# Tensor-engine schedule of the second layer's block loop: score and value products issued in column groups

A Trainium2 kernel in raw Bass, reviewed for correctness before it was run.

## The reference

~~~python
import numpy as np
import jax
import jax.numpy as jnp
def _softmax(x, axis=-1):
    return jax.nn.softmax(x, axis=axis)
def _gelu(x):
    return jax.nn.gelu(x, approximate=True)
def _silu(x):
    return jax.nn.silu(x)
def _sigmoid(x):
    return jax.nn.sigmoid(x)
def _layernorm(x, axis=-1, eps=1e-05):
    m = jnp.mean(x, axis=axis, keepdims=True)
    v = jnp.var(x, axis=axis, keepdims=True)
    return (x - m) / jnp.sqrt(v + eps)
def _scatter_add(tgt, idx, src, axis=0):
    return tgt.at[idx].add(src)
def _segment_sum(src, seg, n):
    return jax.ops.segment_sum(src, seg, n)
kernel_name = 'mk_gnn_resnorm_d2_gnn_r16_cf1a6d'
def setup_inputs(seed: int=0):
    np.random.seed(seed)
    _w = jnp.asarray
    def _rec_inputs():
        import jax
        import jax.numpy as jnp
        _gk = jax.random.key(seed)
        x = -0.000202 + 1 * jax.random.normal(jax.random.fold_in(_gk, 1), (6250, 128), jnp.float32)
        src = jax.random.randint(jax.random.fold_in(_gk, 2), (200000,), 0, 6250, jnp.int32)
        dst = jax.random.randint(jax.random.fold_in(_gk, 3), (200000,), 0, 6250, jnp.int32)
        _o = jnp.argsort(dst, stable=True)
        src = src[_o]
        dst = dst[_o]
        edge_type_8 = jax.random.randint(jax.random.fold_in(_gk, 13), (200000,), 0, 8, jnp.int32)
        node_type_4 = jax.random.randint(jax.random.fold_in(_gk, 14), (6250,), 0, 4, jnp.int32)
        return (x, src, dst, edge_type_8, node_type_4)
    x, src, dst, edge_type_8, node_type_4 = _rec_inputs()
    def _L0_gnn_setup():
        import jax, jax.numpy as jnp
        import numpy as np
        N_NODES = 3125
        N_EDGES = 37500
        D = 128
        key = jax.random.key(seed)
        k1, k2, k3, k4, k5 = jax.random.split(key, 5)
        x = jax.random.normal(k1, (N_NODES, D), dtype=jnp.float32)
        W = jax.random.normal(k2, (D, 2 * D), dtype=jnp.float32) * (1.0 / np.sqrt(2 * D))
        b = jax.random.normal(k3, (D,), dtype=jnp.float32) * 0.01
        src = jax.random.randint(k4, (N_EDGES,), 0, N_NODES, dtype=jnp.int32)
        dst = jax.random.randint(k5, (N_EDGES,), 0, N_NODES, dtype=jnp.int32)
        return {'x': x, 'W': W, 'b': b, 'src': src, 'dst': dst}
    _L0_gnn_all = _L0_gnn_setup()
    _L0_gnn_in = {k: v for k, v in _L0_gnn_all.items() if k in ('W', 'b')}
    del _L0_gnn_all
    def _L1_gnn_setup():
        import jax, jax.numpy as jnp
        import numpy as np
        import math
        HIDDEN = 128
        N_NODES = 3125
        N_EDGES = 50000
        N_NTYPES = 4
        N_ETYPES = 8
        def _type_matmul(h, W, types):
            out = jnp.zeros_like(h)
            for t in range(W.shape[0]):
                out = out + jnp.where((types == t)[:, None], h @ W[t], 0.0)
            return out
        def _sparse_softmax(scores, indices, n_segments):
            seg_max = jnp.maximum(jax.ops.segment_max(scores, indices, num_segments=n_segments), -1000000000.0)
            exp_s = jnp.exp(scores - seg_max[indices])
            seg_sum = jax.ops.segment_sum(exp_s, indices, num_segments=n_segments)
            return exp_s / (seg_sum[indices] + 1e-10)
        key = jax.random.key(seed)
        ks = jax.random.split(key, 10)
        x = jax.random.normal(ks[0], (N_NODES, HIDDEN), dtype=jnp.float32)
        edge_index = jax.random.randint(ks[1], (2, N_EDGES), 0, N_NODES, dtype=jnp.int64 if jax.config.read('jax_enable_x64') else jnp.int32)
        edge_type = jax.random.randint(ks[2], (N_EDGES,), 0, N_ETYPES, dtype=jnp.int32)
        node_type = jax.random.randint(ks[3], (N_NODES,), 0, N_NTYPES, dtype=jnp.int32)
        W_Q = jax.random.normal(ks[4], (N_NTYPES, HIDDEN, HIDDEN), dtype=jnp.float32) * 0.02
        W_K = jax.random.normal(ks[5], (N_NTYPES, HIDDEN, HIDDEN), dtype=jnp.float32) * 0.02
        W_V = jax.random.normal(ks[6], (N_NTYPES, HIDDEN, HIDDEN), dtype=jnp.float32) * 0.02
        W_edge = jax.random.normal(ks[7], (N_ETYPES, HIDDEN, HIDDEN), dtype=jnp.float32) * 0.02
        mu = jnp.ones((N_ETYPES,), dtype=jnp.float32)
        return {'x': x, 'edge_index': edge_index, 'edge_type': edge_type, 'node_type': node_type, 'W_Q': W_Q, 'W_K': W_K, 'W_V': W_V, 'W_edge': W_edge, 'mu': mu}
    _L1_gnn_all = _L1_gnn_setup()
    _L1_gnn_in = {k: v for k, v in _L1_gnn_all.items() if k in ('W_Q', 'W_K', 'W_V', 'W_edge', 'mu')}
    del _L1_gnn_all
    return {'x': x, 'src': src, 'dst': dst, 'edge_type_8': edge_type_8, 'node_type_4': node_type_4, 'L0_gnn_W': _L0_gnn_in['W'], 'L0_gnn_b': _L0_gnn_in['b'], 'L1_gnn_W_Q': _L1_gnn_in['W_Q'], 'L1_gnn_W_K': _L1_gnn_in['W_K'], 'L1_gnn_W_V': _L1_gnn_in['W_V'], 'L1_gnn_W_edge': _L1_gnn_in['W_edge'], 'L1_gnn_mu': _L1_gnn_in['mu']}
def reference(x, src, dst, edge_type_8, node_type_4, L0_gnn_W, L0_gnn_b, L1_gnn_W_Q, L1_gnn_W_K, L1_gnn_W_V, L1_gnn_W_edge, L1_gnn_mu):
    import jax
    import jax.numpy as jnp
    def _L0_gnn_ref(x, W, b, src, dst):
        import jax, jax.numpy as jnp
        import numpy as np
        N_NODES = 3125
        N_EDGES = 37500
        D = 128
        N = x.shape[0]
        neigh_sum = jax.ops.segment_sum(x[src], dst, num_segments=N)
        deg = jax.ops.segment_sum(jnp.ones_like(src, dtype=x.dtype), dst, num_segments=N)
        mean = neigh_sum / jnp.maximum(deg, 1.0)[:, None]
        neigh_agg = jnp.where(deg[:, None] > 0, mean, x)
        h = jnp.concatenate([x, neigh_agg], axis=-1)
        return jax.nn.relu(h @ W.T + b)
    def _L1_gnn_ref(x, edge_index, edge_type, node_type, W_Q, W_K, W_V, W_edge, mu):
        import jax, jax.numpy as jnp
        import numpy as np
        import math
        HIDDEN = 128
        N_NODES = 3125
        N_EDGES = 50000
        N_NTYPES = 4
        N_ETYPES = 8
        def _type_matmul(h, W, types):
            out = jnp.zeros_like(h)
            for t in range(W.shape[0]):
                out = out + jnp.where((types == t)[:, None], h @ W[t], 0.0)
            return out
        def _sparse_softmax(scores, indices, n_segments):
            seg_max = jnp.maximum(jax.ops.segment_max(scores, indices, num_segments=n_segments), -1000000000.0)
            exp_s = jnp.exp(scores - seg_max[indices])
            seg_sum = jax.ops.segment_sum(exp_s, indices, num_segments=n_segments)
            return exp_s / (seg_sum[indices] + 1e-10)
        N, d = x.shape
        scale = math.sqrt(d)
        src, dst = (edge_index[0], edge_index[1])
        Q = _type_matmul(x, W_Q, node_type)
        K = _type_matmul(x, W_K, node_type)
        V = _type_matmul(x, W_V, node_type)
        q_dst = Q[dst]
        k_src = K[src]
        k_t = _type_matmul(k_src, W_edge, edge_type)
        scores = jnp.sum(q_dst * k_t, axis=-1) / scale
        scores = scores * mu[edge_type]
        attn = _sparse_softmax(scores, dst, N)
        weighted_v = V[src] * attn[:, None]
        out = jax.ops.segment_sum(weighted_v, dst, num_segments=N)
        return out
    edge_index = jnp.stack([src, dst])
    x = _layernorm(x + _L0_gnn_ref(x, L0_gnn_W, L0_gnn_b, src, dst), axis=-1)
    x = _layernorm(x + _L1_gnn_ref(x, edge_index, edge_type_8, node_type_4, L1_gnn_W_Q, L1_gnn_W_K, L1_gnn_W_V, L1_gnn_W_edge, L1_gnn_mu), axis=-1)
    return x
_drawn_inputs = setup_inputs
def setup_inputs(seed=0):
    import zlib
    import numpy as np
    out = dict(_drawn_inputs(seed))
    spreads = {'L1_gnn_mu': (1.0, 0.6)}
    factors = {'L0_gnn_b': 8.0, 'L1_gnn_W_Q': 8.0, 'L1_gnn_W_K': 8.0, 'L1_gnn_W_edge': 8.0}
    for name, (base, spread) in spreads.items():
        noise = np.random.default_rng([zlib.crc32(name.encode()), seed]).standard_normal(out[name].shape)
        drawn = base * np.exp(spread * noise) if base else spread * noise
        out[name] = jnp.asarray(drawn.astype(out[name].dtype))
    for name, factor in factors.items():
        out[name] = (out[name] * factor).astype(out[name].dtype)
    return out
~~~

## The kernel before

This version passed the check below.

Parts that the change does not touch are left out, as marked.

~~~python
from collections import namedtuple
from contextlib import ExitStack
import concourse.bass as bass
from concourse import mybir
ALU = mybir.AluOpType
ACT = mybir.ActivationFunctionType
AX = mybir.AxisListType.X
F32 = mybir.dt.float32
BF16 = mybir.dt.bfloat16
I32 = mybir.dt.int32
U32 = mybir.dt.uint32
P = 128
RUN = 8
COLS = 2 * RUN
BLOCK = COLS * P
WIN = 64
EDGE = WIN // 2
NW = 7
GCOLS = 18
HALF = 7
PERIOD = 2 * HALF + GCOLS
HOT_RING = 9
BATCH = 3
SLOTS1 = 3
NEG = -2.0 ** 100
FAR_PLACE = 2.0 ** 14
NONE = 1.0e9
LN_EPS = 1e-5
SUM_EPS = 1e-10
Block = namedtuple("Block", "b par u fill")
Tile = namedtuple("Tile", "t k turn")
def gnn_kernel(nc, x, src, dst, etype, ntype, w0, b0, wq, wk, wv, we, mu, out):
    N, D = x.shape
    E = src.shape[0]
    NT = wq.shape[0]
    ET = we.shape[0]
    assert D == P and NT * D == 512 and ET * D == 1024
    TILES = -(-N // P)
    LAST = N - (TILES - 1) * P
    NPAD = TILES * P
    NBLK = -(-E // BLOCK)
    EDGE_COLS = NBLK * COLS
# ... lines 43 to 45 left out
    NCOLS = -(-E // P)
    CBLKS = -(-NCOLS // P)
    CFULL = E // P
    CTAIL = E - CFULL * P
    NAT = CBLKS * P
    NGR = NAT // PERIOD
    SLOTS = GCOLS * NW
    KEYS = TILES * NW
    KEY_W = KEYS + KEYS % 2
    BATCHES = GCOLS // BATCH
    MID = KEYS // 2
    TW = 3 * D + 2
    assert (NCOLS - 1) % PERIOD >= 2 * HALF
    ND = TILES
    RUNS = 3
    AWAY = 1.0e6
    FAR_TILE = 125
    FAR_TILES = N // FAR_TILE
    COPY = 50
    GEN_PAIRS = (TILES + 1) // 2
    FAR_RUNS = NAT // 2
    LOOPS = (TILES - 3) // 2
    assert TILES * PERIOD >= NCOLS and NBLK == 2 * TILES and TILES % 2 == 1 and CFULL // P == CBLKS - 1 and CTAIL > 0
    assert FAR_TILES * FAR_TILE == N and N % COPY == 0 and NPAD + FAR_TILE <= ROWS1 and COPY <= P - EDGE
    SCALE = float(D) ** -0.5
    with ExitStack() as ctx:
        def sb(name, shape, dt=F32):
            return ctx.enter_context(nc.sbuf_tensor(name, shape, dt))
        def sem(name):
            return ctx.enter_context(nc.semaphore(name))
        table = nc.dram_tensor("kv_table", (NPAD * ET, 2 * D), F32, kind="Internal").ap()
        table_rows = table.rearrange("(n e) c -> n (e c)", e=ET)
        x1_dram = nc.dram_tensor("x1_rows", (ROWS1, D), F32, kind="Internal").ap()
        typed_dram = nc.dram_tensor("x1_typed", (D, NT, ROWS1), F32, kind="Internal").ap()
        digit_dram = nc.dram_tensor("digit_rows", (3, NBLK * BLOCK), BF16, kind="Internal").ap()
        part_dram = nc.dram_tensor("x_part_rows", (NPAD, TW), BF16, kind="Internal").ap()
        y_dram = nc.dram_tensor("y_all", (2 * ROWS1, D), F32, kind="Internal").ap()
        SUMS = TILES * TW // 2 + TILES % 2 + HOT_RING * (KEY_W + P) // 2 + 2 * (D + 1) + 4 * P
# ... lines 84 to 92 left out
        work = sb("work", [P, 2 * NAT + 2 * NT * D])
        ring = sb("ring", [P, 4 * COLS * 2 * D])
        stage = sb("stage", [P, 2], U32)
        identf = sb("identf", [P, P])
# ... lines 97 to 159 left out
        by_window = lambda t: t.rearrange("p (t w) -> p t w", w=WIN)
        keep = SLOTS1 * COLS * 2 * D
        ring_part, ring_high = parts(ring, [0], keep), parts(ring, [keep + NT * D], 4 * COLS * 2 * D)
        wq_s = by_type(ring[:, keep:keep + NT * D])
        wk_s, wv_s = (by_type(ring_part(NT * D)) for _ in range(2))
# ... lines 165 to 198 left out
        later_part = parts(sums, [0], SUMS)
        slot_flat = [ring[:, u * COLS * 2 * D:(u + 1) * COLS * 2 * D] for u in range(SLOTS1)]
        kv_ring = [t.rearrange("p (j c) -> p j c", c=2 * D) for t in slot_flat]
        prob = later_part(COLS * P).rearrange("p (j w) -> p j w", w=P)
        moves = [later_part(BLOCK // 2).bitcast(BF16) for _ in range(2)]
        state = later_part(D + 1)
# ... lines 205 to 208 left out
        far_typed = by_type(later_part(NT * D))
        far_part = parts(prob.rearrange("p j w -> p (j w)"), [0], COLS * P)
        far_rows = far_part(4 * D).rearrange("p (j c) -> p j c", c=2 * D)
        far_away, far_probT = (far_part(2 * P).rearrange("p (j n) -> p j n", n=P) for _ in range(2))
# ... lines 213 to 218 left out
        quads = [ctx.enter_context(nc.psum_tensor(f"banks{i}", [P, 4, 512], F32)) for i in range(2)]
# ... lines 220 to 222 left out
        L = {n: sem("loaded_" + n) for n in ("src", "dst", "etype", "w0", "weights", "small")}
# ... lines 224 to 299 left out
        keysT_ready = sem("keysT_ready")
        score_ps = sem("score_ps")
        largest_ready = sem("largest_ready")
        max_ready = sem("max_ready")
# ... lines 304 to 306 left out
        probT_ps = sem("probT_ps")
        prob_copied = sem("prob_copied")
        values_ps = sem("values_ps")
        state_ready = sem("state_ready")
        rows_ready = sem("rows_ready")
# ... lines 312 to 370 left out
        CONSTS = 13
        key_j = check_a.bitcast(I32)[:, 0:KEY_W]
        PAIRS = [-(-(TILES - v) // 2) for v in range(2)]
        FILLS0 = -(-NBLK // SLOTS1)
        TABLES = 13
        KEY_BANK = (4, 5, 4, 5)
        PROB_BANK = (6, 4, 5, 6)
        DIGIT_OPS = 9
        DIGIT_STEP = 4
# ... lines 380 to 392 left out
        FRONT_BANK = {TILES - 1: 0, TILES - 2: 4}
# ... lines 394 to 415 left out
        def _(sp):
# ... lines 417 to 538 left out
            for b in range(NBLK):
                sp.wait_ge(score_ps, b + 1)
                if b + 3 <= NBLK:
                    load_typed(b + 3)
# ... lines 543 to 562 left out
        def _(pool):
# ... lines 564 to 639 left out
            for b in range(NBLK):
                if b >= SLOTS1:
                    pool.wait_ge(values_ps, b - SLOTS1 + 1)
                for j in range(min(COLS, NCOLS - b * COLS)):
                    gather(b % SLOTS1, j, key_idx[:, b * COLS + j:b * COLS + j + 1])
        @block.tensor
        def _(pe):
# ... lines 647 to 649 left out
            pe.wait_ge(inside_ready, 1)
            pe.matmul(bank[1][:, 0:1], onesf[:, :], plan[:, 0:1], start=True, stop=True).then_inc(inside_ps, 1)
            pe.sem_inc(pick_ps, HOT_RING)
            pe.sem_inc(slots_ps, 2)
            def tables():
# ... lines 655 to 660 left out
                pe.matmul(bank[3][0:SLOTS, 2 * P:2 * P + NGR], of_slot[:, :],
                          spread_base[:, :, :].rearrange("p b c -> p (b c)"), start=True, stop=True).then_inc(tab_ps, 1)
            def wait_hot(n, q):
                pe.wait_ge(hot_ready, n * BATCHES + (q + 2 * BATCHES + 1))
            def pick(n, c):
# ... lines 666 to 668 left out
                pe.matmul(bank[c % 2][:, 0:KEYS], hot_low[:, c % HOT_RING, :], hot_key[:, c % HOT_RING, 0:KEYS],
                          start=True, stop=True).then_inc(pick_ps, 1)
            def slot_sum(i, h):
                if h == 0:
                    pe.wait_ge(picked_ready, i * GCOLS + (GCOLS + 2))
                    if i == 0:
                        pe.wait_ge(slots_vec, 3)
                mm = pe.matmul(bank[2 + i % 2][0:SLOTS, 0:3 * D + 1], picked[:, i % 2, h, 0:SLOTS], x_parts[:, h, 0:3 * D + 1],
                               start=(h == 0), stop=(h == TILES - 1))
                if h == TILES - 1:
                    mm.then_inc(slots_ps, 1)
            def wait_nodes(i):
                pe.wait_ge(acc_added, added(i) if i > 0 else 1)
            def node_sum(i):
# ... lines 683 to 686 left out
                for o in range(2):
                    mm = pe.matmul(bank[7][:, o * (D + 1):(o + 1) * (D + 1)], slot_hot[i % 2][0:SLOTS, o * P:(o + 1) * P],
                                   slot_rows[i % 2][0:SLOTS, :], start=True, stop=True)
                mm.then_inc(nodes_ps, 1)
            def run_sum(i, h):
                k = 2 * i + h
# ... lines 693 to 696 left out
                for j in range(HALF):
                    mm = pe.matmul(bank[4][:, 0:3 * D + 1], belongs[h][:, j, :], near[k % RUNS][:, j, 0:3 * D + 1],
                                   start=(h == 0 and j == 0), stop=(h == 1 and j == HALF - 1))
                mm.then_inc(runs_ps, 1)
            def transpose_x(tile):
                pe.wait_ge(x_loaded[tile.k], (tile.turn + 1) * 16)
# ... lines 703 to 708 left out
                pe.wait_ge(mean_ready, tile.t + 1)
            def transpose_mean(tile):
                pe.wait_ge(xT_copied, tile.t + 1)
                if tile.t >= TILES - 2:
                    wait_mean(tile)
                pe.transpose(front(tile)[:, P:2 * P], mean_s, identf[:, :]).then_inc(meanT_ps, 1)
            def first_product(tile):
                pe.wait_ge(meanT_copied, tile.t + 1)
                if tile.t == 0:
                    pe.wait_ge(w0_ready, 1)
                at = front(tile)[:, 2 * P:3 * P]
                pe.matmul(at, xT, w0T[:, 0, :], start=True, stop=False)
                pe.matmul(at, meanT, w0T[:, 1, :], start=False, stop=True).then_inc(h_ps, 1)
            def wait_low_copied(tile):
                pe.wait_ge(kw_low, tile.t + 1)
            def wait_high_copied(tile):
                pe.wait_ge(kw_high, tile.t + 1)
            def transpose_typed(tile):
                pe.wait_ge(x1_ready, tile.t + 1)
                if tile.t >= TILES - 3:
                    wait_low_copied(tile)
                pe.transpose(bank[6][:, 0:P], x1_tile[tile.k], identf[:, :]).then_inc(x1T_ps, 1)
            def project_keys(tile, sums):
                pe.wait_ge(typedT_ready, tile.t + 1)
                if tile.t >= TILES - 3:
                    pe.wait_ge(acc_added, sums)
                    wait_high_copied(tile)
                for t in range(NT):
                    mm = pe.matmul(bank[7][:, 0:P], wk_s[:, t, :], x1_typedT[:, t, :], start=(t == 0), stop=(t == NT - 1))
                mm.then_inc(k_ps, 1)
            def project_values(tile):
                for t in range(NT):
                    mm = pe.matmul(bank[5][:, 0:P], x1_typedT[:, t, :], wv_s[:, t, :], start=(t == 0), stop=(t == NT - 1))
                mm.then_inc(v_ps, 1)
            def low_keys(tile):
                pe.wait_ge(kT_ready, tile.t + 1)
                if tile.t == 0:
                    pe.wait_ge(weights_ready, ET)
                pe.matmul(bank[6], kT, we_s[:, 0:4, :], start=True, stop=True).then_inc(low_ps, 1)
            def high_keys(tile):
                pe.matmul(bank[7], kT, we_s[:, 4:8, :], start=True, stop=True).then_inc(high_ps, 1)
            PICK_AT = [-(-c * TILES // GCOLS) for c in range(GCOLS)]
            RUN_AT = (2, 23)
            HOT_AT = [PICK_AT[q * BATCH] - 1 for q in range(1, BATCHES)]
            def l0(i, late, early):
                for h in range(TILES):
                    if i + 1 < ND and h in PICK_AT:
                        pick(i + 1, PICK_AT.index(h))
                    if h == RUN_AT[0]:
                        run_sum(i, 0)
                    if h == 6 and i > 0:
                        node_sum(i - 1)
                    if late:
                        if h == 9:
                            transpose_typed(late)
                        if h == 16:
                            project_keys(late, added(i))
                        if h == 18:
                            project_values(late)
                        if h == 27:
                            low_keys(late)
                        if h == 30:
                            high_keys(late)
                    if h == RUN_AT[1]:
                        run_sum(i, 1)
                    if early:
                        if h == 30:
                            transpose_x(early)
                        if h == 36:
                            transpose_mean(early)
                        if h == 42:
                            first_product(early)
                    if i > 0 and h == 1:
                        pe.wait_ge(runs_vec, 3 * i)
                    if i > 0 and h == 4:
                        wait_nodes(i - 1)
                    if i >= 4 and h == 5:
                        pe.wait_ge(kw_high, i - 2)
                    if late and h == 7:
                        wait_low_copied(late)
                    if late and h == 13:
                        pe.wait_ge(acc_added, added(i))
                    if late and h == 14:
                        wait_high_copied(late)
                    if h == 20:
                        pe.wait_ge(belongs_ready, 2 * i + 2)
                    if early and h == 29:
                        pe.wait_ge(v_spread, early.t + 1)
                    if early and h == 34:
                        wait_mean(early)
                    if i + 1 < ND and h in HOT_AT:
                        wait_hot(i + 1, HOT_AT.index(h) + 1)
                    if i + 1 < ND and h == 44:
                        pe.wait_ge(slots_vec, 3 * i + 6)
                    if i + 1 < ND and h == 46:
                        pe.wait_ge(belongs_ready, 2 * i + 3)
                    if i + 2 < ND and h == TILES - 1:
                        wait_hot(i + 2, 0)
                    slot_sum(i, h)
            def finish_and_begin(old, new):
                transpose_typed(old)
                transpose_mean(new)
                project_keys(old, added(ND))
                project_values(old)
                first_product(new)
                low_keys(old)
                high_keys(old)
            def late_part(tile):
                transpose_typed(tile)
                project_keys(tile, added(ND))
                project_values(tile)
                low_keys(tile)
                high_keys(tile)
            tables()
            cols, pairs = general_start(pe)
            pe.wait_ge(tab_copied, TABLES)
            pe.wait_ge(L["w0"], 16)
            for k in range(2):
                tr = pe.transpose(bank[6][:, k * P:(k + 1) * P], w0_s[:, k * D:(k + 1) * D], identf[:, :])
            tr.then_inc(w0_ps, 1)
            for c in range(GCOLS):
                pick(0, c)
            with pe.Fori(0, cols) as c:
                gate(pe, gen_loaded, c * 16 + 16)
                with pe.Fori(0, pairs) as t:
                    gate(pe, gen_hot_ready, c * GEN_PAIRS + t + 1)
                    for o in range(2):
                        mm = pe.matmul(bank[4][:, o * (D + 1):(o + 1) * (D + 1)], gen_hot[:, o * P:(o + 1) * P],
                                       gen_rows[:, :], start=True, stop=True)
                    mm.then_inc(gen_ps, 1)
            pe.wait_ge(x_low, 2 * (TILES // 7))
            sweep(l0)
            transpose_x(tile(TILES - 2))
            node_sum(ND - 1)
            finish_and_begin(tile(TILES - 3), tile(TILES - 2))
            transpose_x(tile(TILES - 1))
            finish_and_begin(tile(TILES - 2), tile(TILES - 1))
            late_part(tile(TILES - 1))
            pe.wait_ge(keys_nat, 1)
            pe.wait_ge(picked_ready, ND * GCOLS + 2)
            pe.wait_ge(slots_vec, ND * 3 + 6)
            for b in range(CBLKS):
                tr = pe.transpose(bank[b // 4][:, b % 4 * P:b % 4 * P + P], key_f[:, b * P:(b + 1) * P], identf[:, :])
                if b % 4 == 3 or b == CBLKS - 1:
                    tr.then_inc(keys_ps, 1)
            def mask(k):
                pe.wait_ge(moves_loaded[k.par], 16 * (k.b // 2 + 1))
                for q in range(4):
                    pe.matmul(bank[q], places[:, :], moves[k.par][0:4, q * 512:(q + 1) * 512], start=True, stop=False,
                              skip_group_check=True)
            def score(k):
                for g in range(4):
                    if g == 0:
                        pe.wait_ge(queries_ready, k.b + 2)
                    elif g == 1 and k.b + 2 <= NBLK:
                        wait_window(k.b + 2)
                    elif g >= 2:
                        pe.wait_ge(keysT_ready, k.b * 4 + g + 1)
                    mm = pe.matmul(bank[g], queries[:, :], keysT[:, g, :], start=False, stop=True, skip_group_check=True)
                mm.then_inc(score_ps, 1)
            def transpose_keys(k, half):
                for g in range(2 * half, 2 * half + 2):
                    if g % 2 == 0:
                        rows_of = min(RUN, NCOLS - k.b * COLS - half * RUN)
                        if half == 1 and k.b > 0:
                            pe.wait_ge(prob_copied, k.b * 4 - 1)
                        pe.wait_ge(l1_rows[2 * k.u + half], (k.fill * RUN + rows_of) * 16)
                    for j in range(4):
                        tr = pe.transpose(bank[KEY_BANK[g]][:, j * P:(j + 1) * P], kv_ring[k.u][:, g * 4 + j, 0:D],
                                          identf[:, :])
                    tr.then_inc(keysT_ps, 1)
            def transpose_prob(k, ahead):
                for g in range(4):
                    if g == 0:
                        pe.wait_ge(prob_ready, k.b + 1)
                    elif g < 3 and ahead:
                        pe.wait_ge(keysT_ready, (k.b + 1) * 4 + g)
                    elif g == 3:
                        pe.wait_ge(prob_copied, k.b * 4 + 1)
                    for j in range(4):
                        at = (g * 4 + j) * P
                        tr = pe.transpose(bank[PROB_BANK[g]][:, j * P:(j + 1) * P], probT[:, at:at + P], identf[:, :])
                    tr.then_inc(probT_ps, 1)
            def wait_prob(k):
                pe.wait_ge(prob_copied, k.b * 4 + 4)
            def values(k):
                for j in range(COLS):
                    mm = pe.matmul(bank[7][:, 0:D], prob[:, j, :], kv_ring[k.u][:, j, D:2 * D],
                                   start=(j == 0), stop=(j == COLS - 1))
                mm.then_inc(values_ps, 1)
            def wait_window(w):
                pe.wait_ge(typed_loaded[w % 2], 16 * (w // 2 + 1))
            def project_window(w):
                at = (2 + w % 2) * WIN
                for t in range(NT):
                    mm = pe.matmul(bank[7][:, at:at + WIN], wq_s[:, t, :], typed_rows[w % 2][:, t, :], start=(t == 0),
                                   stop=(t == NT - 1))
                mm.then_inc(queries_ps, 1)
            def far_begin(i):
                gate(pe, far_loaded, i * 32 + 32)
                for t in range(NT):
                    mm = pe.matmul(bank[7][:, P:2 * P], wq_s[:, t, :], far_typed[:, t, :], start=(t == 0), stop=(t == NT - 1))
                mm.then_inc(far_q_ps, 1)
                gate(pe, far_q_ready, i + 1)
            def far(it, c):
                gate(pe, far_gathered, it * 32 + 32)
                for j in range(2):
                    tr = pe.transpose(bank[4][:, j * P:(j + 1) * P], far_rows[:, j, 0:D], identf[:, :])
                tr.then_inc(far_keys_ps, 1)
                gate(pe, far_hot_ready, it + 1)
                for j in range(2):
                    pe.matmul(bank[5 + j][:, 0:P], far_away[:, j, :], far_neg[:, :], start=True, stop=False,
                              skip_group_check=True)
                gate(pe, far_keys_ready, it + 1)
                for j in range(2):
                    mm = pe.matmul(bank[5 + j][:, 0:P], far_q, far_kT[:, j * P:(j + 1) * P], start=False, stop=True,
                                   skip_group_check=True)
                mm.then_inc(far_score_ps, 1)
                gate(pe, far_prob_ready, it + 1)
                for j in range(2):
                    tr = pe.transpose(bank[4][:, (2 + j) * P:(3 + j) * P], far_prob[:, j * P:(j + 1) * P], identf[:, :])
                tr.then_inc(far_probT_ps, 1)
                gate(pe, far_probT_ready, it + 1)
                for j in range(2):
                    mm = pe.matmul(bank[7][:, 0:D], far_probT[:, j, :], far_rows[:, j, D:2 * D], start=(j == 0), stop=(j == 1))
                mm.then_inc(far_values_ps, 1)
            pe.wait_ge(far_init, 1)
            far_sweep(pe, far_begin, far, lambda i: None)
            pe.wait_ge(keys_ready, 4)
            pe.wait_ge(places_ready, 2)
            pe.wait_ge(l1_init, 1)
            pe.wait_ge(far_over, 1)
            for w in range(2):
                wait_window(w)
                project_window(w)
            transpose_keys(blk(0), 0)
            for n in range(NBLK + 1):
                old, new, older = blk(n), blk(n + 1), blk(n - 1)
                if old:
                    if n == 0:
                        pe.wait_ge(keysT_ready, 2)
                    transpose_keys(old, 1)
                    mask(old)
                    score(old)
                if older:
                    wait_prob(older)
                if old and n + 2 <= NBLK:
                    project_window(n + 2)
                if older:
                    values(older)
                if new:
                    transpose_keys(new, 0)
                if old:
                    transpose_prob(old, 1 if new else 0)
        @block.scalar
        def _(act):
            for c in range(2):
                load_nat(act, c)
            def split(c, at, s):
                act.activation(x_parts[:, 7 * c:7 * c + 7, at:at + D], x_nat[:, 7 * c:7 * c + 7, :], ACT.Copy).then_inc(s, 1)
            last = TILES // 7
            for c in range(last + 1):
                if c < last:
                    act.wait_ge(x_part_loaded[c], 16 if c < last - 1 else 32)
                    split(c, 0, x_high)
                if c > 0:
                    act.wait_ge(x_rest, 2 * c - 1)
                    split(c - 1, D + 1, x_low)
                    act.wait_ge(x_rest, 2 * c)
                    split(c - 1, 2 * D + 1, x_low)
            act.wait_ge(consts_ready, CONSTS)
            act.wait_ge(x_low, 2 * last)
            act.activation(acc_flat, zeros[:, 0:1].broadcast_to([P, (TILES + 1) * (D + 1)]), ACT.Copy).then_inc(acc_ready, 1)
            act.sem_inc(picked_ready, 2)
            act.sem_inc(kw_high, 1)
            def tables():
                act.wait_ge(tab_ps, 1)
                for b in range(CBLKS // 4):
                    at = slice(b * 512, (b + 1) * 512)
                    act.activation(by_period(col_keys[:, 0, at])[:, :, 2 * HALF:], by_period(bank[b])[:, :, 2 * HALF:], ACT.Copy
                                   ).then_inc(tab_copied, 1)
                    act.activation(by_period(col_ids[:, at].bitcast(I32))[:, :, 0:2 * HALF], by_period(bank[b])[:, :, 0:2 * HALF],
                                   ACT.Copy).then_inc(tab_copied, 1)
                    act.activation(col_keys[:, 1, at], bank[4 + b], ACT.Copy).then_inc(tab_copied, 1)
            def take(n, c, par):
                act.wait_ge(pick_ps, n * GCOLS + (HOT_RING + c + 1))
                act.activation(picked[:, par, :, c * NW:(c + 1) * NW],
                               bank[c % 2][:, 0:KEYS].rearrange("p (h w) -> p h w", w=NW), ACT.Copy).then_inc(picked_ready, 1)
            def copy_x(tile):
                act.wait_ge(xT_ps, tile.t + 1)
                act.activation(xT, front(tile)[:, 0:P], ACT.Copy).then_inc(xT_copied, 1)
            def copy_mean(tile):
                act.wait_ge(meanT_ps, tile.t + 1)
                act.activation(meanT, front(tile)[:, P:2 * P], ACT.Copy).then_inc(meanT_copied, 1)
            def deviation(tile):
                act.wait_ge(var_ready, tile.t + 1)
                act.activation(rstd[:, :], aggr[:, 1:2], ACT.Sqrt, bias=eps_col[:, 0:1]).then_inc(std_ready, 1)
            def copy_key(tile):
                act.wait_ge(k_ps, tile.t + 1)
                act.activation(kT, bank[7][:, 0:P], ACT.Copy).then_inc(kT_ready, 1)
            def copy_projected(tile):
                act.wait_ge(v_ps, tile.t + 1)
                wait_row(act, tile)
                act.activation(kv_of(tile)[:, :, D:2 * D], bank[5][:, 0:P].unsqueeze(1).broadcast_to([P, ET, D]), ACT.Copy
                               ).then_inc(v_spread, 1)
            def copy_high(tile):
                act.wait_ge(high_ps, tile.t + 1)
                act.activation(kv_of(tile)[:, 4:8, 0:D], by_type(bank[7]), ACT.Copy).then_inc(kw_high, 1)
            def l0(i, late, early):
                for c in range(GCOLS):
                    if i + 1 < ND:
                        if c == 0:
                            act.wait_ge(slots_ps, i + 2)
                        take(i + 1, c, (i + 1) % 2)
                    if late and c == 5:
                        copy_key(late)
                    if late and c == 7:
                        copy_projected(late)
                    if late and c == 11:
                        copy_high(late)
                    if early and c == 11:
                        copy_x(early)
                    if early and c == 13:
                        copy_mean(early)
                    if early and c == 16:
                        deviation(early)
            def late_part(tile):
                copy_key(tile)
                copy_projected(tile)
                copy_high(tile)
            act.sem_inc(v_spread, 1)
            def finish_and_begin(old, new):
                copy_mean(new)
                copy_key(old)
                copy_projected(old)
                deviation(new)
                copy_high(old)
            tables()
            act.wait_ge(w0_ps, 1)
            act.activation(w0T[:, :, :], by_type(bank[6][:, 0:2 * P]), ACT.Copy).then_inc(w0_ready, 1)
            for c in range(GCOLS):
                take(0, c, 0)
            sweep(l0)
            copy_x(tile(TILES - 2))
            finish_and_begin(tile(TILES - 3), tile(TILES - 2))
            copy_x(tile(TILES - 1))
            finish_and_begin(tile(TILES - 2), tile(TILES - 1))
            late_part(tile(TILES - 1))
            for q in range(4):
                act.wait_ge(keys_ps, q + 1)
                at = slice(q * 512, min(NAT, (q + 1) * 512))
                act.activation(key_idx[:, at].bitcast(I32), bank[q][:, 0:at.stop - at.start], ACT.Copy).then_inc(keys_ready, 1)
            def exponent(k):
                act.wait_ge(max_ready, k.b + 1)
                act.activation(probT, scores, ACT.Exp, bias=negmax[:, k.par:k.par + 1],
                               accum_out=part_sum[:, k.par:k.par + 1]).then_inc(prob_ready, 1)
                act.activation(corr[:, k.par:k.par + 1], floor2[:, k.par, 1:2], ACT.Exp, scale=-1.0,
                               bias=negmax[:, k.par:k.par + 1]).then_inc(corr_ready, 1)
            def copy_keys(k, half):
                for g in range(2 * half, 2 * half + 2):
                    act.wait_ge(keysT_ps, k.b * 4 + g + 1)
                    act.activation(keysT[:, g, :], bank[KEY_BANK[g]], ACT.Copy).then_inc(keysT_ready, 1)
            def y_deviation(n):
                act.wait_ge(y_var, n + 1)
                act.activation(rstd[:, :], aggr[:, 1:2], ACT.Sqrt, bias=eps_col[:, 0:1]).then_inc(y_std, 1)
            def far(it, c):
                gate(act, far_keys_ps, it + 1)
                act.activation(far_kT, bank[4][:, 0:2 * P], ACT.Copy).then_inc(far_keys_ready, 1)
                gate(act, far_max_ready, it + 1)
                act.activation(far_prob.rearrange("p (j n) -> p j n", n=P), far_scores, ACT.Exp, bias=far_new, accum_out=far_sum)
                act.activation(far_corr, far_old, ACT.Exp, scale=-1.0, bias=far_new).then_inc(far_prob_ready, 1)
                gate(act, far_probT_ps, it + 1)
                act.activation(far_probT, bank[4][:, 2 * P:4 * P].rearrange("p (j n) -> p j n", n=P), ACT.Copy
                               ).then_inc(far_probT_ready, 1)
            def far_end(i):
                gate(act, far_var, i + 1)
                act.activation(far_rstd, aggr[:, 1:2], ACT.Sqrt, bias=eps_col[:, 0:1]).then_inc(far_std, 1)
            def far_begin(i):
                gate(act, far_q_ps, i + 1)
                act.activation(far_q, bank[7][:, P:2 * P], ACT.Copy).then_inc(far_q_ready, 1)
            far_sweep(act, far_begin, far, far_end)
            copy_keys(blk(0), 0)
            for n in range(NBLK + 1):
                old, new, older = blk(n), blk(n + 1), blk(n - 1)
                if old:
                    copy_keys(old, 1)
                    exponent(old)
                if new:
                    copy_keys(new, 0)
                if older and older.b % 2 == 1:
                    y_deviation(older.b // 2)
            y_deviation(PAIRS1 - 1)
        @block.vector
        def _(dve):
            steps = [0]
            def setup(ins):
                steps[0] += 1
                ins.then_inc(setup_vec, 1)
                dve.wait_ge(setup_vec, steps[0])
            blks = lambda t: t.rearrange("p (b e) -> p b e", e=P)
            along = lambda t: t.unsqueeze(2).broadcast_to([P, CBLKS, P])
            dve.wait_ge(consts_ready, CONSTS)
            dve.tensor_copy(iota_k[:, :], key_j)
            dve.tensor_copy(iota_n[:, :], small_i[:, 0:P])
            dve.tensor_copy(iota_s[:, :], small_i[:, :])
# ... lines 1114 to 1252 left out
            TV = 7
# ... lines 1254 to 1294 left out
            def digit_op(k):
                dve.wait_ge(*((digit_vec, k) if k else (keys_nat, 1)))
                X, Y, Z = (digits[:, i, :] for i in range(3))
# ... lines 1298 to 1409 left out
            def maximum(k):
                dve.wait_ge(score_ps, k.b + 1)
                dve.reduce_max(largest[:, :], scores, AX).then_inc(largest_ready, 1)
                dve.wait_ge(largest_ready, k.b + 1)
# ... lines 1414 to 1420 left out
            def update(k):
# ... lines 1422 to 1424 left out
                dve.scalar_tensor_tensor(state[:, D:D + 1], state[:, D:D + 1], corr[:, at], part_sum[:, at], ALU.mult, ALU.add)
                dve.wait_ge(values_ps, k.b + 1)
                dve.scalar_tensor_tensor(state[:, 0:D], state[:, 0:D], corr[:, at], bank[7][:, 0:D], ALU.mult, ALU.add
                                         ).then_inc(state_ready, 1)
# ... lines 1429 to 1453 left out
            def copy_prob(k):
                for g in range(4):
                    dve.wait_ge(probT_ps, k.b * 4 + g + 1)
                    dve.tensor_copy(prob[:, g * 4:(g + 1) * 4, :].rearrange("p a b -> p (a b)"), bank[PROB_BANK[g]]
                                    ).then_inc(prob_copied, 1)
            def far(it, c):
                dve.tensor_scalar(far_dst, dst_n[:, bass.ds(c * 2, 2)], far_off, None, ALU.add).then_inc(far_vec, 1)
# ... lines 1461 to 1499 left out
            for n in range(NBLK + 1):
                old, new, older = blk(n), blk(n + 1), blk(n - 1)
                if old:
                    maximum(old)
                if older:
                    update(older)
                    keep_rows(older.par, older.b)
                if n + 2 <= NBLK:
                    copy_queries(n + 2)
                if new:
                    next_floor(old, n % 2)
                pair = older.b // 2 if older and older.par else None
                if pair is not None:
                    finish(pair, older.b + 1, pair % 2, x1_loaded[pair % 2], 16 * (pair // 2 + 1))
                if old:
                    copy_prob(old)
                if pair is not None:
                    if pair == 2:
# ... lines 1518 to 1523 left out
_INS = ["x", "src", "dst", "edge_type_8", "node_type_4", "L0_gnn_W", "L0_gnn_b", "L1_gnn_W_Q", "L1_gnn_W_K",
        "L1_gnn_W_V", "L1_gnn_W_edge", "L1_gnn_mu"]
def kernel(**inputs):
# ... lines 1527 to 1532 left out
    for name in _INS:
        a = _np.ascontiguousarray(inputs[name])
        arrays[f"in_{name}_dram"] = a
        args.append(nc.dram_tensor(f"in_{name}_dram", a.shape, _mybir.dt.from_np(a.dtype), kind="ExternalInput").ap())
    args.append(nc.dram_tensor("out_0_dram", inputs["x"].shape, _mybir.dt.float32, kind="ExternalOutput").ap())
# ... lines 1538 to 1541 left out
~~~

## The change

The edit shortens the time the tensor engine sits idle in the attention loop. Each block's value product is split into four groups of four columns, and each group starts once its own quarter of the transposed probabilities has been copied. Groups 0 and 1 run at the end of the block's own trip. Groups 2 and 3 run in the next trip, around the second half of that trip's score products, so the engine has work while keys and probabilities are being copied.

~~~diff
--- before.py
+++ after.py
@@ -855,18 +855,19 @@
                 pe.wait_ge(moves_loaded[k.par], 16 * (k.b // 2 + 1))
                 for q in range(4):
                     pe.matmul(bank[q], places[:, :], moves[k.par][0:4, q * 512:(q + 1) * 512], start=True, stop=False,
                               skip_group_check=True)
-            def score(k):
-                for g in range(4):
+            def score(k, groups):
+                for g in groups:
                     if g == 0:
                         pe.wait_ge(queries_ready, k.b + 2)
                     elif g == 1 and k.b + 2 <= NBLK:
                         wait_window(k.b + 2)
                     elif g >= 2:
                         pe.wait_ge(keysT_ready, k.b * 4 + g + 1)
                     mm = pe.matmul(bank[g], queries[:, :], keysT[:, g, :], start=False, stop=True, skip_group_check=True)
-                mm.then_inc(score_ps, 1)
+                if g == 3:
+                    mm.then_inc(score_ps, 1)
             def transpose_keys(k, half):
                 for g in range(2 * half, 2 * half + 2):
                     if g % 2 == 0:
                         rows_of = min(RUN, NCOLS - k.b * COLS - half * RUN)
@@ -888,15 +889,15 @@
                     for j in range(4):
                         at = (g * 4 + j) * P
                         tr = pe.transpose(bank[PROB_BANK[g]][:, j * P:(j + 1) * P], probT[:, at:at + P], identf[:, :])
                     tr.then_inc(probT_ps, 1)
-            def wait_prob(k):
-                pe.wait_ge(prob_copied, k.b * 4 + 4)
-            def values(k):
-                for j in range(COLS):
+            def values(k, g):
+                pe.wait_ge(prob_copied, k.b * 4 + g + 1)
+                for j in range(g * 4, g * 4 + 4):
                     mm = pe.matmul(bank[7][:, 0:D], prob[:, j, :], kv_ring[k.u][:, j, D:2 * D],
-                                   start=(j == 0), stop=(j == COLS - 1))
-                mm.then_inc(values_ps, 1)
+                                   start=(j == 0), stop=(j == COLS - 1), skip_group_check=True)
+                if g == 3:
+                    mm.then_inc(values_ps, 1)
             def wait_window(w):
                 pe.wait_ge(typed_loaded[w % 2], 16 * (w // 2 + 1))
             def project_window(w):
                 at = (2 + w % 2) * WIN
@@ -948,19 +949,23 @@
                     if n == 0:
                         pe.wait_ge(keysT_ready, 2)
                     transpose_keys(old, 1)
                     mask(old)
-                    score(old)
+                    score(old, (0, 1))
                 if older:
-                    wait_prob(older)
+                    values(older, 2)
+                if old:
+                    score(old, (2, 3))
+                if older:
+                    values(older, 3)
                 if old and n + 2 <= NBLK:
                     project_window(n + 2)
-                if older:
-                    values(older)
                 if new:
                     transpose_keys(new, 0)
                 if old:
                     transpose_prob(old, 1 if new else 0)
+                    values(old, 0)
+                    values(old, 1)
         @block.scalar
         def _(act):
             for c in range(2):
                 load_nat(act, c)
~~~

## The check

The check is the build for the chip, then a run in the instruction-level simulator with its race detector on. The run must end, and the outputs must be finite and agree with the reference within bounds. The ways it can end:

A. it passes
B. a data race: two accesses to the same memory (SBUF, PSUM or DRAM) that nothing orders, a PSUM bank conflict among them
C. a semaphore race: a wait that different increments can meet, or an increment or clear that is not ordered with a wait and can change what the wait sees
D. deadlock or hang: instructions wait on each other for ever, whether the build finds the cycle, the simulator stops, or the run times out
E. NaN or inf turns up in an output or on the way
F. wrong values: finite, but they differ from the reference by more than the check allows
G. a read of memory that was never written or still holds another tile's data, or an access out of bounds
H. the build refuses the kernel: no space, an operand or instruction that the hardware rules do not allow, or a check of the builder such as low-precision accumulation
I. the chip stops the program with an error

## The review, before the run

With E = 200000 and BLOCK = 2048, NBLK is 98, so the loop runs trips n = 0..98. The main risk is bank 7. It now holds an open sum across a trip boundary and also receives the query windows.

**Bank 7, written-bits.** `values(k, 0)` opens the sum with `start=(j == 0)`. Groups 1, 2 and 3 accumulate, and j = 15 closes it. The tensor engine issues these between group 1 (end of trip n) and group 2 (trip n+1):
- `transpose_keys(old, 1)` into banks 4 and 5;
- `mask` into banks 0–3;
- `score(old, (0, 1))` into banks 0 and 1.

Between groups 2 and 3 it issues only `score(old, (2, 3))`, into banks 2 and 3. The one other bank-7 writer is `project_window`, whose `start=(t == 0)` would clear the bank's bits. It now follows `values(older, 3)` and precedes `values(old, 0)`, so no sum is open when it runs. The PSUM page of the Trainium skill says a start clears bits over the whole 2 KiB bank, so this placement is essential, and it holds.

**Bank 7, tensor writes against vector reads.** The vector engine reads bank 7 in `update(older)` and, by its place in the loop, `copy_queries(n + 2)`. In trip n both stand before `copy_prob(old)`.
- `values(old, 0)` waits for `prob_copied >= 4n + 1`, which `copy_prob(old)` raises. In-order completion on the vector engine therefore puts both reads first.
- The earlier code already relied on such order: the first operation in `update` carries no increment of its own.
- Groups 2 and 3 run before `values_ps` rises, and `update` waits for that.
- `project_window(n + 2)` comes after `score` group 0 waited for `queries_ready >= n + 2`, so the previous window copy is done.

**prob.** Group g is read after `prob_copied >= 4b + g + 1`. It is rewritten by the next block's `copy_prob`, which follows `update(older)` and its wait on all of `values_ps`.

**Bank 6.** `transpose_prob` g = 0 needs the previous block's g = 3 copy finished. The removed `wait_prob` gave that; `values(older, 3)` now waits for the same count, 4(n-1) + 4, earlier in the trip.

**Banks 4 and 5.** `transpose_keys(old, 1)` still waits for `4b - 1`. `transpose_keys(new, 0)` still follows the `keysT_ready` waits of score groups 2 and 3. `transpose_prob` g = 1 and 2 keep their waits.

**keysT, queries, typed_rows.** All four score groups still precede `transpose_keys(new, 0)` and `project_window(n + 2)`. The scalar engine's rewrite of keysT and the query rewrite therefore cannot overtake them. The load after `score_ps` fills `typed_rows[(b+3)%2]`, not the half that window b+2 uses.

**Counts.** `score` raises its semaphore only when the last g is 3, once per block. `values` does the same, giving 98 increments each. The waits in `update` and in the gather loop (`b - SLOTS1 + 1`) are unchanged. Trip 0 has no older block. Trip 98 issues only groups 2 and 3 of block 97.

**Deadlock.** This is the least trusted place, since the tensor engine now blocks on probability copies at the end of a trip.
- `transpose_prob` g = 3 already waited for 4n + 1, so the wait in `values(old, 0)` adds nothing.
- Group 1 needs 4n + 2, which needs only `probT_ps` at 4n + 2, already issued.
- `finish` stands before `copy_prob`, and the scalar engine's `y_deviation` needs it. `y_deviation` follows `copy_keys(new, 0)`, whose transposes the tensor engine has already issued.
- Groups 2 and 3 need only the previous trip's copies. Those wait for transposes issued before this trip.

**kv_ring.** A slot is regathered only after group 3 raises `values_ps`. Both halves' row waits precede every value product.

**Builder and numerics.** `skip_group_check=True` is already used by the mask and score pair. Accumulation order j = 0..15, dtypes and shapes are unchanged.

Chances: A 0.89, B 0.04, C 0.01, D 0.02, E 0.005, F 0.02, G 0.005, H 0.01, I 0.00.

Forecast: A

## The result

The version failed with a data race.

~~~text
PsumBankConflict: PSUM bank conflict (core 0): DVE READ(banks1) and the earlier PE WRITE(banks1) both use PSUM bank 7, partitions 0-31, and nothing orders them: the earlier instruction is PE instruction #4958 and engine DVE is only synchronized with PE instructions through #4954. Two engines may not access one 2048-byte PSUM bank within the same 32-partition quadrant at the same time, reads included and whether or not their bytes overlap (here partitions 0-127 on PE and 0-127 on DVE): the bank is one single-ported RAM per partition and the hardware does not arbitrate. On trn2 the NEFF runs to completion and NRT reports TRAINIUM_NC_ERROR_TYPE_PSUM_COLLISION (NRT_EXEC_COMPLETED_WITH_ERR, code 1004), a colliding read can return corrupted data and a colliding Activation or DVE write is mostly dropped; measured for every pairing of a PE write, an Activation read or write and a DVE read or write in one block, clean across quadrants and across banks. Order the two with a semaphore wait, or put them on different banks. (neuron-cc's scheduler fences such pairs, in a pass concourse does not run; Tile serializes the accesses to each PSUM bank.)
Prior Instruction I-15587 :  PE Matmult out=[dt.float32@banks1_set+1728:[[2048, 128], [1, 64]]] in=[dt.float32@sums_set+5314:[[12352, 128], [1, 64]], dt.float32@ring_set+12672:[[16384, 128], [1, 128]]] start_tensor_calc=False stop_tensor_calc=True tile_size=(128, 128) tile_position=(0, 0)  update:S[queries_ps]++1
Current Instruction I-32128 : DVE TensorScalarPtr wait:S[values_ps]>=1 out=[dt.float32@sums_set+4096:[[12352, 128], [1, 128]]] in=[dt.float32@sums_set+4096:[[12352, 128], [1, 128]], dt.float32@corr_set:[[2, 128], [1, 1]], dt.float32@banks1_set+1536:[[2048, 128], [1, 128]]] op0=AluOpType.mult reverse0=False op1=AluOpType.add reverse1=False apply_transpose=False is_tensor_scalar_addr=False is_scalar_tensor_tensor=True is_tensor_tensor_scan=False negate_second_output=False  update:S[state_ready]++1
~~~

## The repair

A later version passed the same check. Against the failing version:

~~~diff
--- before.py
+++ after.py
@@ -893,23 +893,23 @@
             def values(k, g):
                 pe.wait_ge(prob_copied, k.b * 4 + g + 1)
                 for j in range(g * 4, g * 4 + 4):
                     mm = pe.matmul(bank[7][:, 0:D], prob[:, j, :], kv_ring[k.u][:, j, D:2 * D],
                                    start=(j == 0), stop=(j == COLS - 1), skip_group_check=True)
                 if g == 3:
                     mm.then_inc(values_ps, 1)
             def wait_window(w):
                 pe.wait_ge(typed_loaded[w % 2], 16 * (w // 2 + 1))
-            def project_window(w):
+            def project_window(w, alone):
                 at = (2 + w % 2) * WIN
                 for t in range(NT):
-                    mm = pe.matmul(bank[7][:, at:at + WIN], wq_s[:, t, :], typed_rows[w % 2][:, t, :], start=(t == 0),
-                                   stop=(t == NT - 1))
+                    mm = pe.matmul(bank[7][:, at:at + WIN], wq_s[:, t, :], typed_rows[w % 2][:, t, :],
+                                   start=(alone and t == 0), stop=(t == NT - 1), skip_group_check=True)
                 mm.then_inc(queries_ps, 1)
             def far_begin(i):
                 gate(pe, far_loaded, i * 32 + 32)
                 for t in range(NT):
                     mm = pe.matmul(bank[7][:, P:2 * P], wq_s[:, t, :], far_typed[:, t, :], start=(t == 0), stop=(t == NT - 1))
                 mm.then_inc(far_q_ps, 1)
                 gate(pe, far_q_ready, i + 1)
             def far(it, c):
                 gate(pe, far_gathered, it * 32 + 32)
@@ -935,36 +935,36 @@
                 mm.then_inc(far_values_ps, 1)
             pe.wait_ge(far_init, 1)
             far_sweep(pe, far_begin, far, lambda i: None)
             pe.wait_ge(keys_ready, 4)
             pe.wait_ge(places_ready, 2)
             pe.wait_ge(l1_init, 1)
             pe.wait_ge(far_over, 1)
             for w in range(2):
                 wait_window(w)
-                project_window(w)
+                project_window(w, True)
             transpose_keys(blk(0), 0)
             for n in range(NBLK + 1):
                 old, new, older = blk(n), blk(n + 1), blk(n - 1)
                 if old:
                     if n == 0:
                         pe.wait_ge(keysT_ready, 2)
                     transpose_keys(old, 1)
                     mask(old)
                     score(old, (0, 1))
                 if older:
                     values(older, 2)
                 if old:
                     score(old, (2, 3))
+                if old and n + 2 <= NBLK:
+                    project_window(n + 2, not older)
                 if older:
                     values(older, 3)
-                if old and n + 2 <= NBLK:
-                    project_window(n + 2)
                 if new:
                     transpose_keys(new, 0)
                 if old:
                     transpose_prob(old, 1 if new else 0)
                     values(old, 0)
                     values(old, 1)
         @block.scalar
         def _(act):
             for c in range(2):
~~~

## Why

**The fault.** The change moved the window's tensor-engine writes to the wrong side of a semaphore increment. In the version before, each trip that had both issued `project_window(n + 2)` first and then `values(older)`, whose last matmul raised `values_ps`. After the change the order is `values(older, 3)`, which raises `values_ps`, and only then `project_window(n + 2)`.

Both write bank 7. The value sum takes columns 0 to 127. The window takes 64 columns from `at = (2 + w % 2) * WIN`.

On the vector engine, `update(older)` does `dve.wait_ge(values_ps, k.b + 1)` and then reads `bank[7][:, 0:D]`. Before the change that wait also covered the window's matmuls, because they stood earlier in the tensor engine's order. After it, the wait covers nothing past the last value matmul. The window's matmuls can write bank 7 while `update` reads it.

**The message, counted out.**
- The vector instruction waits for `values_ps >= 1`, so its block is 0. That is `update(blk(0))` in trip n = 1, where the window is w = 3.
- Bank 7 starts at element 3 × 512 = 1536 of `banks1`, which is the vector engine's read offset.
- The write offset is 1728 = 1536 + 192, and (2 + 3 % 2) × 64 = 192, so it is window 3.
- The last known point is #4954 and the conflicting instruction is #4958. `project_window` issues NT = 4 matmuls, #4955 to #4958, and the last carries `queries_ps`. So #4954 is the final value matmul, which raises `values_ps`.

The columns are disjoint, but the conflict is judged by bank and quadrant. By the code the same pair recurs in trips 1 to 96, wherever both `older` and a window n + 2 exist. The tool printed only the first.

No other printed wait orders the pair. Score group 0 waits for `queries_ready >= n + 2` before the window, which concerns an earlier copy and not the read in `update(older)`.

**The repair.** Moving `project_window` to stand before `values(older, 3)` removes the race. `values_ps` again rises after the window's four matmuls, so the wait in `update` covers them. The next bank-7 write after that read is `values(old, 0)`. It waits for `prob_copied`, raised by `copy_prob(old)`, which comes after `update(older)` on the vector engine. This is a real ordering, not a silenced check.

The `alone` argument is the price of the move. Groups 0 to 2 of the sum are now still open when the window is written. The Trainium skill's PSUM page says a start clears the written-bits of the whole 2 KiB bank. With `start=True` there, group 3 would overwrite the partial sum instead of adding to it (not run).

With `start=False` the window is still right. `values(..., 0)` at j = 0 cleared the bank's bits, and later value matmuls set them only in columns 0 to 127. The window's first matmul therefore overwrites and the next three add. In trip 0 and before the loop no sum is open, so `alone` is true and the start stays.

The `skip_group_check=True` added to the window matmul concerns, by its name, the check of accumulation groups and orders nothing. Whether the version would be refused without it is not shown.

**Not settled.** The parts of the repair were not run separately. Keeping the window last and making the tensor engine wait for the read in `update`, for instance on `state_ready`, would also order the pair, at the cost of a stall (not run).

## On a chip

Yes, whenever the two accesses overlap in time: the Trainium skill's PSUM page reports that a TensorE write and a VectorE read of one bank and quadrant raise `PSUM_COLLISION` even at disjoint columns, with status 1004, and that a colliding reader mostly gets some wrong data. Here the read feeds `state`, so attention sums could be corrupted. Whether they would overlap on a chip is not shown, as it was not run. No wait holds `update` behind the window's matmuls, but `maximum(old)`, which waits for the last score group, stands before `update(older)` on the vector engine and may delay the read past them.

## The review in hindsight

The review picked out bank 7 as the main risk and then closed it too early. Of the window it wrote: "It now follows `values(older, 3)` and precedes `values(old, 0)`, so no sum is open when it runs", and called the placement essential. That is right for the written-bits, but the same placement puts the window after the increment of `values_ps`.

In the next section it wrote "Groups 2 and 3 run before `values_ps` rises, and `update` waits for that." Of the bank-7 writes that come after `values_ps` rises, it set `values(old, 0)` against that read, but not the window. It checked `project_window(n + 2)` only against the copy of an earlier window, through `queries_ready >= n + 2`, and not against the read in `update(older)`.

Two printed places showed it: the new order `values(older, 3)` then `project_window(n + 2)`, and `update`, whose printed lines wait only on `values_ps` before reading `bank[7][:, 0:D]`.

The count of `prob_copied` against `values(old, 0)`, which the repair still relies on, was right.

## What to carry to other kernels

When instructions are reordered around a semaphore increment, list every write to the bank that now falls after it: a consumer's wait on that increment covers nothing that the producer issues after the instruction carrying it. Check each write against every access by another engine to the same bank and quadrant, not just the reader of its own columns. If the cure moves a second group inside an open sum of the same bank and quadrants, its start flag would make the rest of that sum overwrite, because a start clears the written-bits of the whole bank in the quadrants it writes. Before dropping the start, check that the bits of the second group's own columns are clear at that point, since without a start it adds where they are set.
